# A change to a kernel

A Trainium2 kernel in raw Bass. Each change is traced through the code before it is run; then its result is given, and at the end why.

## The inputs

The reference program's inputs, by name, type and shape:

~~~text
x: float32 [4096, 256]
adj: int32 [4096, 4096]
L0_gnn_W_self: float32 [256, 256]
L0_gnn_b_self: float32 [256]
L0_gnn_W_nb: float32 [256, 256]
L0_gnn_b_nb: float32 [256]
L0_gnn_W_comb: float32 [512, 256]
L0_gnn_b_comb: float32 [256]
L0_ffn_Wg: float32 [256, 8]
L0_ffn_bg: float32 [8]
L0_ffn_W1: float32 [8, 256, 256]
L0_ffn_b1: float32 [8, 256]
L0_ffn_W2: float32 [8, 256, 256]
L0_ffn_b2: float32 [8, 256]
~~~

## The kernel

This version passes the check below. Parts that the changes do not touch are left out, as marked.

~~~python
import math
from contextlib import ExitStack
import concourse.bass as bass
from concourse import mybir
ALU = mybir.AluOpType
ACT = mybir.ActivationFunctionType
AX = mybir.AxisListType
F32 = mybir.dt.float32
F16 = mybir.dt.float16
F8 = mybir.dt.float8e4
BF16 = mybir.dt.bfloat16
I32 = mybir.dt.int32
U32 = mybir.dt.uint32
P = 128
# ... lines 15 to 17 left out
XS = 2.0 ** 11
def gnn_moe_kernel(nc, x, adj, W_self, b_self, W_nb, b_nb, W_comb, b_comb, Wg, bg, W1, b1, W2, b2, out):
    N, D = x.shape
    E, _, H = W1.shape
    NT = N // P
    B = 4
    NG = NT // B
    KT = D // P
    NQ = N // G
    TT = 2 * P
    CAP = N + TT
    ET = (2 * N + E * (TT - 1)) // TT
    EA = -(-(N - E * (TT - 1)) // TT)
    EB = ET - EA
    DUM = ET - 2 * N // TT
    ROWS = E * CAP + DUM * TT
# ... lines 34 to 45 left out
    adj_v = adj.rearrange("(b k r e) (g j) -> k e g r b j", b=G, k=NG, r=Q, e=B, g=G)
    yp_v = yp_dram[0:2 * N, :].rearrange("(k p e) d -> k p (e d)", k=NG, p=P, e=2 * B)
    with ExitStack() as ctx:
        def sb(name, shape, dt):
            return ctx.enter_context(nc.sbuf_tensor(name, shape, dt))
        def sem(name):
            return ctx.enter_context(nc.semaphore(name))
        bank = [ctx.enter_context(nc.psum_tensor(f"bank{i}", [P, 512], F32)) for i in range(8)]
# ... lines 54 to 67 stand in the diff
        rows_f = rows[:, :].rearrange("p (t d) -> p t d", t=NT)
        row32 = rows[:, :].bitcast(I32).rearrange("p (t d) -> p t d", t=NT)
        z_flat = sb("z_flat", [P, NT * (D + 1)], F16)
        z_hi = z_flat[:, :].rearrange("p (t d) -> p t d", t=NT)
        z_lo = sb("z_lo", [P, NT, D], F16)
# ... lines 73 to 75 left out
        w12 = sb("w12", [P, E, 2, 2, KT, H], F16)
        wst = sb("wst", [P, 2, KT, H], F32)
        b1c = sb("b1c", [P, E, KT], F32)
        wg_f = sb("wg_f", [P, KT, E], F32)
        wg_s = sb("wg_s", [P, 2, KT, E], F16)
        bg_bc = sb("bg_bc", [P, E], F32)
        const_bc = sb("const_bc", [P, D], F32)
# ... lines 83 to 85 left out
        ident = sb("ident", [P, P], F16)
        upper = sb("upper", [P, P], F16)
        ones = sb("ones", [P, P], F16)
        iota8 = sb("iota8", [P, E], F32)
        region = sb("region", [P, 1, E + 1], F32)
        carry = sb("carry", [P, NG], F32)
        st6 = sb("st6", [P, B, 6], F32)
        ve = sb("ve", [P, NT], F32)
# ... lines 94 to 100 stand in the diff
        rdeg = sb("rdeg", [P, 4], F32)
        tsum = xh[:, 2:4, :]
        lg = sb("lg", [P, B, E], F32)
# ... lines 104 to 107 left out
        both = sb("both", [P, B, E], F16)
        base = sb("base", [P, B + 1, E], F16)
# ... lines 110 to 119 left out
        fmx = sb("fmx", [P, 4], BF16)
# ... lines 121 to 123 left out
        fin = sb("fin", [P, 2], F32)
        scw = sb("scw", [P, 5], F32)
# ... lines 126 to 159 left out
        def cut_setup(n):
            cuts[0] += n
            assert cuts[0] <= 2 * E * KT * H
            return setup_mem[:, cuts[0] - n:cuts[0]]
        wraw = cut_setup(4 * KT * D).rearrange("p (w t n) -> p w t n", w=4, t=KT)
        wT = cut_setup(2 * KT * D).rearrange("p (w t n) -> p w t n", w=2, t=KT)
        mv = cut_setup(2 * B).rearrange("p (t n) -> p t n", t=B)
        nbx = cut_setup(NT)
        mean = cut_setup(NT)
# ... lines 169 to 174 stand in the diff
            cuts[1] += n
            assert cuts[1] <= 8 * NQ
            return ring[:, cuts[1] - n:cuts[1]]
        R = 8
        erow = cut(2 * R * RW).bitcast(F16).rearrange("p (a s n) -> p a s n", a=R, s=2)
# ... lines 180 to 182 left out
        ehl = cut(2 * TT * KT).bitcast(F16).rearrange("p (a q t n) -> p a q t n", a=2, q=2, t=KT)
# ... lines 184 to 206 left out
        etp16 = [b_[:, :].bitcast(F16) for b_ in tps]
        mask32 = [mask[:, i].rearrange("p b j -> p (b j)").bitcast(U32).rearrange("p (b k w) -> p b k w", b=G, k=NG) for i in range(2)]
        maskT32 = [maskT[:, i].bitcast(U32).rearrange("p (k b w) -> p b k w", b=G, k=NG) for i in range(4)]
        maskT8 = [maskT[:, i].rearrange("p (k m e) -> p k m e", k=NG, e=B) for i in range(4)]
        s_w, s_small, s_b12 = sem("weights_loaded"), sem("small_loaded"), sem("expert_biases_loaded")
        s_x = [sem("x0_loaded"), sem("x1_loaded"), sem("x2_loaded"), sem("x4_loaded"), sem("x6_loaded")]
        s_iot, s_b2 = sem("table_iotas"), sem("b2_loaded")
        s_io, s_cst, s_idt, s_pad = sem("iotas"), sem("constants"), sem("identity"), sem("pad_rows")
        s_wtp, s_wtc, s_fold, s_wfh, s_scw = (sem(n) for n in (
            "weights_transposed", "wT_copied", "weights_folded", "fold_hi", "fold_scales"))
        s_gi = sem("gather_indices")
# ... lines 218 to 227 stand in the diff
            "degree_chain", "acc_read", "x1_made", "stats2_chain", "variance2", "rstd2"))
        s_xh2, s_hi2, s_lo2, s_tp2, s_xT2, s_lgp = (sem(n) for n in (
            "normalised2", "hi2", "lo2", "transposed2", "transposed2_copied", "logits_product"))
        s_lg = sem("logits")
        s_rc, s_both, s_sl, s_rkp, s_slot = (sem(n) for n in ("route_chain", "one_hots", "slot_chain", "ranks", "slots"))
        s_sc = [sem("first_half_dispatched"), sem("second_half_dispatched")]
        s_ew, s_emx, s_emr, s_ech, s_es, s_eh, s_el = (sem(n) for n in (
            "expert_weights_loaded", "expert_max", "expert_max_sums", "expert_chain", "expert_scales",
            "expert_hi", "expert_lo"))
        s_tch, s_tab, s_dum = (sem(n) for n in ("table_chain", "tables", "dummies_written"))
        s_padw, s_gap, s_pow, s_eb = sem("pads_written"), sem("logit_gaps"), sem("gap_powers"), sem("power_base")
        s_er = [sem(f"expert_rows_loaded{i}") for i in range(R)]
        s_etp, s_idc, s_exT, s_ehp, s_eg, s_ehi, s_elo, s_eyp, s_ey = (sem(n) for n in (
            "e_transposed", "e_numbers_copied", "e_transposed_copied", "e_hidden_product", "e_hidden", "e_hidden_hi", "e_hidden_lo",
            "e_out_product", "e_out"))
        s_ysc = [sem(f"outputs_scattered{i}") for i in range(RY)]
        s_padr, s_yh, s_tdg, s_tps = sem("pad_places"), sem("last_half_of_pairs_loaded"), sem("table_columns"), sem("table_spread")
        s_g2, s_gt = sem("gate_steps"), sem("outputs_weighted")
        s_yl, s_o1, s_o2, s_out = [sem(f"pairs_loaded{i}") for i in range(Y)], sem("first_added"), sem("second_added"), sem("out_written")
        class Chain:
            def __init__(self, eng, s, base):
                self.eng, self.s, self.base, self.n = eng, s, base, 0
            def __call__(self, ins):
                self.n += 1
                ins.then_inc(self.s, 1)
                self.eng.wait_ge(self.s, self.base + self.n)
        def flat(a, t):
            return a[:, at(t), :].rearrange("p o n -> p (o n)")
        def spread(a, n=B):
            return a[:, :].rearrange("p (o e) -> p o e", o=1).to_broadcast((P, n, E))
        def at(t, n=1):
            return slice(t, t + n) if isinstance(t, int) else bass.ds(t, n)
# ... lines 260 to 267 stand in the diff
            run(eng, step, None, end)
        def run(eng, step, loops, end, n=B, done=0):
            for t in range(done, end):
                step(t, t, t)
        LAST_RANKS, EARLY_PE, EARLY_DVE = NT + PR - B, 1, 1
        TAB1 = EA
        def live(known, lag, total=None):
            total = NT if total is None else total
            return known is None or 0 <= known - lag < total
        def write_pad(eng, e):
# ... lines 278 to 296 stand in the diff
            for lag in lags:
                if live(known, lag, ET):
                    held[lag] = kept.get(u - lag)
                    if held[lag] is None:
                        held[lag] = eng.value_load(tab[0:1, 1, at(t - lag)], min_val=0, max_val=E - 1)
                    kept[u - lag] = held[lag]
            held["tiles"] = {j: r for j, r in kept.items() if j > u - max(lags)}
        XCUT = (0, 1, 2, 4, 6, NG)
        def load_x(eng, i, quadrants):
            a, b = XCUT[i:i + 2]
            for g in quadrants:
                eng.dma_start(x_sb[Q * g:Q * g + Q, B * a:B * b, :].rearrange("p (k e) d -> p k (e d)", e=B),
                              x_v[g, a:b].rearrange("k c n -> c k n")).then_inc(s_x[i], 16)
        def write_half(eng, h):
            eng.wait_ge(s_o2, NG + h)
            t = NT - B + h * B // 2
            for g in range(G):
                eng.dma_start(out_v[g, NG - 1, :, h * B // 2 * D:(h + 1) * B // 2 * D],
                              x_sb[Q * g:Q * g + Q, t:t + B // 2, :].rearrange("p e d -> p (e d)")).then_inc(s_out, 16)
        def apart(eng):
            eng.nop(nofuse=True)
# ... lines 318 to 332 stand in the diff
                s = 2 * (t % 2)
                if t >= 2:
                    sp.wait_ge(s_mD, t - 1)
                for g in range(G):
                    sp.dma_start(stage[Q * g:Q * g + Q, s], adj_v[t // B, t % B, g, :, 0:2, :]).then_inc(s_adj[s], 16)
            def load_expert(k):
                if k:
                    sp.wait_ge(s_el, 2 * k)
                for w, m in enumerate((W1, W2)):
                    sp.dma_start(wst[:, w], m[k].rearrange("(t p) n -> p t n", p=P)).then_inc(s_ew, 16)
            def write_dummy(i):
                q = E * CAP + i * TT
                sp.dma_start(xs_dram[q:q + TT, :].rearrange("(p s) n -> p s n", s=2),
                             pad[:, :, :].to_broadcast((P, 2, RW))).then_inc(s_dum, 16)
# ... lines 347 to 361 stand in the diff
                if t == EA:
                    sp.wait_ge(s_dum, 16 * DUM)
                    sp.wait_ge(s_padw, 16 * E)
                    sp.wait_ge(s_tab, 4)
                    sp.wait_ge(s_sc[1], 16 * NT)
                if t == R:
                    sp.wait_ge(s_padr, 1)
# ... lines 369 to 371 left out
                if t >= R:
                    sp.wait_ge(s_etp, t - R + 1)
                    sp.wait_ge(s_idc, t - R + 1)
                    apart(sp)
                row = sp.value_load(tab[0:1, 0, at(t)], min_val=0, max_val=ROWS - TT)
                sp.dma_start(erow_f[:, a], xs_dram[bass.ds(row, TT), :].rearrange("(p s) n -> p s n", s=2)).then_inc(s_er[a], 16)
                if t == R - 1:
                    sp.wait_ge(s_mm, NT)
# ... lines 380 to 409 left out
        def _(pool):
            gp = nc.gpsimd
# ... lines 412 to 431 left out
            def rstd(k):
                pool.wait_ge(s_ve, k + 1)
                gp.tensor_tensor(rs[:, at(B * k, B)], ve[:, at(B * k, B)], mhalf[:, :], ALU.pow).then_inc(s_rs, 1)
                pool.wait_ge(s_rs, k + 1)
                gp.tensor_tensor(nbx[:, at(B * k, B)], mean[:, at(B * k, B)], rs[:, at(B * k, B)], ALU.mult).then_inc(s_nb, 1)
            def gather(t):
                s = 2 * (t % 2) + 1
                if t >= 2:
                    pool.wait_ge(s_mA, t - 1)
                for b in (2, 3):
                    gp.indirect_dma_start(
                        out=stage[:, s, b - 2, :], out_offset=None, in_=adj_q[:, :],
                        in_offset=bass.IndirectOffsetOnAxis(ap=gidx[:, 0:1], axis=0),
                        element_offset=(b * NQ + t // B * P + t % B) * N).then_inc(s_adj[s], 16)
            def dispatch(t):
                pool.wait_ge(s_lo2, t + 1)
                pool.wait_ge(s_hi2, t + 1)
                pool.wait_ge(s_slot, t // B + 1)
                for c in range(2):
                    gp.indirect_dma_start(
                        out=xs_dram[:, :], out_offset=bass.IndirectOffsetOnAxis(ap=slot[:, t, c:c + 1], axis=0),
                        in_=rows_f[:, t, :], in_offset=None).then_inc(s_sc[t // (NT // 2)], 16)
            def powers_of_e(k):
                if k == 0:
# ... lines 456 to 480 stand in the diff
                    t = s - X1
                    pool.wait_ge(s_ve2, t + 1)
# ... lines 483 to 489 stand in the diff
                        dispatch(sent)
                        sent += 1
            def scatter(t):
# ... lines 493 to 495 left out
                for s in range(2):
                    gp.indirect_dma_start(
                        out=yp_dram[:, :], out_offset=bass.IndirectOffsetOnAxis(ap=enum[:, a, s:s + 1], axis=0),
                        in_=ysb[:, a, s, :], in_offset=None, bounds_check=2 * N - 1, oob_is_err=False).then_inc(s_ysc[a], 16)
            for t in range(ET):
                scatter(t)
# ... lines 502 to 512 stand in the diff
            def masks(t, u, known):
                s = 2 * (u % 2) + 1
                act.wait_ge(s_adj[s], 32 * (div(t, u, known, 0, 2) + 1))
                if known is None or known >= 2:
                    act.wait_ge(s_T, t - 1)
# ... lines 518 to 555 stand in the diff
                        act.wait_ge(s_lgp, t - LOGIT)
                    apart(act)
                    sc.copy(xT[:, :], tp2[:, :]).then_inc(s_xT2, 1)
                if live(known, NORM):
# ... lines 560 to 566 stand in the diff
            def expert_hi(k):
                act.wait_ge(s_es, k + 1)
# ... lines 569 to 575 stand in the diff
                a = j % RY
                act.wait_ge(s_ey, j + 1)
                act.wait_ge(s_idc, j + 1)
                apart(act)
                for s in range(2):
                    last = sc.activation(ysb[:, a, s, :], ysb[:, a, s, :], ACT.Copy, scale=gate[:, a, s:s + 1])
                last.then_inc(s_gt, 1)
            def expert_step(t, u, known):
# ... lines 584 to 588 left out
                for h in range(KT):
                    act.wait_ge(s_ehp, 2 * t + h + 1)
                    sc.activation(ehid[:, u % 2, h, :], hps[2 * (u % 2) + h][:, 0:TT], ACT.Gelu,
                                  bias=b1c[:, bass.ds(ex, 1), h], scale=sc1[:, bass.ds(ex, 1)]).then_inc(s_eg, 1)
# ... lines 593 to 607 left out
        def _(dve):
            v = nc.vector
            def stats_a(k):
# ... lines 611 to 619 left out
                v.tensor_scalar(ve[:, at(B * k, B)], mv[:, :, 1],
                                EPS, XS ** -2, ALU.add, ALU.mult).then_inc(s_ve, 1)
# ... lines 622 to 626 left out
            v.tensor_scalar(identf[:, :], diff[:, :], 0.0, None, ALU.is_equal).then_inc(s_idt, 1)
            v.tensor_scalar(ident[:, :], diff[:, :], 0.0, None, ALU.is_equal).then_inc(s_idt, 1)
            v.tensor_scalar(upper[:, :], diff[:, :], 0.0, None, ALU.is_gt).then_inc(s_idt, 1)
            v.memset(ones[:, :], 1.0).then_inc(s_idt, 1)
            v.memset(m100[:, :], -100.0).then_inc(s_cst, 1)
            v.memset(onesE[:, :], 1.0).then_inc(s_cst, 1)
            v.memset(z_hi[:, :, D:D + 1], 1.0).then_inc(s_cst, 1)
            v.memset(base[:, :, :], 0.0)
            v.memset(carry[:, :], 1.0).then_inc(s_cst, 1)
# ... lines 636 to 642 stand in the diff
            def masks(t, u, known):
                s = 2 * (u % 2)
                if known is None or known >= 2:
                    dve.wait_ge(s_T, t - 1)
                dve.wait_ge(s_adj[s], 64 * (div(t, u, known, 0, 2) + 1))
                apart(dve)
                v.tensor_scalar(mask[:, u % 2, 0:2, :], stage[:, s], 0.0, None, ALU.is_gt, saturate=False).then_inc(s_mD, 1)
            def mask_transpose(t, u, known):
                dve.wait_ge(s_mD, t + 1)
                dve.wait_ge(s_mA, t + 1)
# ... lines 653 to 688 stand in the diff
            ch(v.tensor_tensor(fmr[:, 0:1], fmr[:, 0:1], fmr[:, 2:3], ALU.max))
# ... lines 690 to 703 stand in the diff
                    dve.wait_ge(s_rs2, i + 1)
                    if known is None or known - NORM >= 2:
# ... lines 706 to 726 stand in the diff
                    dve.wait_ge(s_hi2, i + 1)
                    v.tensor_tensor(row16[:, at(i), D:2 * D].rearrange("p o d -> p (o d)"), xh[:, (u - NORM) % 2, :],
                                    row16[:, at(i), 0:D].rearrange("p o d -> p (o d)"), ALU.subtract).then_inc(s_lo2, 1)
                if live(known, X1):
                    dve.wait_ge(s_x1, j + 1)
                    apart(dve)
                    v.bn_stats(st6[:, r, :], flat(x_sb, j)).then_inc(s_s2, 1)
                    dve.wait_ge(s_s2, 2 * j + 1)
                    apart(dve)
# ... lines 736 to 742 stand in the diff
                    expert_max(div(t, u, known, EMAX, B))
                if u % B == ESCALE % B and live(known, ESCALE):
                    expert_scales(div(t, u, known, ESCALE, B))
                if u % B == ESPLIT % B and live(known, ESPLIT):
                    expert_lo(div(t, u, known, ESPLIT, B))
                if live(known, SCORE):
                    i = t - SCORE
                    dve.wait_ge(s_lgp, i + 1)
                    v.scalar_tensor_tensor(lg[:, (u - SCORE) % B, :], lbank[(u - SCORE) % 2][:, 0:E], scw[:, 3:4], bg_bc[:, :],
                                           ALU.mult, ALU.add).then_inc(s_lg, 1)
# ... lines 753 to 784 left out
            def choose(k):
# ... lines 786 to 790 left out
                for b_ in range(B):
                    last = v.max(top[:, b_, :], lg[:, b_, :])
                ch(last)
                v.tensor_tensor(dgap[:, :, :], top[:, :, 1:2], top[:, :, 0:1], ALU.subtract).then_inc(s_gap, 1)
                for b_ in range(B):
                    last = v.max_index(tidx[:, b_, :], top[:, b_, :], lg[:, b_, :])
# ... lines 797 to 799 left out
                for c in range(2):
                    last = v.tensor_tensor(hot[:, c], spread(iota8), tidf[:, :, c:c + 1].to_broadcast((P, B, E)), ALU.is_equal)
# ... lines 802 to 809 left out
            def slots(k):
# ... lines 811 to 823 left out
                for c in range(2):
                    last = v.tensor_tensor(pick[:, c], hot[:, c], rk[:, :, :], ALU.mult)
# ... lines 826 to 937 left out
            for h in range(2):
                dve.wait_ge(*((s_yl[Y - 1], 16 * (NG // Y)), (s_yh, 16))[h])
                t, es = NT - B + h * B // 2, slice(h * B // 2, (h + 1) * B // 2)
                xh_ = x_sb[:, t:t + B // 2, :]
                v.tensor_tensor(xh_, xh_, yin[Y - 1][:, es, 0, :], ALU.add).then_inc(s_o1, 1)
                dve.wait_ge(s_o1, NG + h)
                v.tensor_tensor(xh_, xh_, yin[Y - 1][:, es, 1, :], ALU.add).then_inc(s_o2, 1)
        @block.tensor
        def _(pe):
            mm = nc.tensor.matmul
            PARTS = ((0, 0), (1, 0), (0, 1))
            pe.wait_ge(s_idt, 1)
            pe.wait_ge(s_w, 48)
            for w in range(2):
                for kt in range(KT):
                    for dt in range(KT):
# ... lines 954 to 978 stand in the diff
                return last
            def product(out_, lhs, w, first, final):
                n = 0
                for xp, wp in PARTS:
                    for kt in range(KT):
                        last = mm(out_, lhs(xp * KT + kt), w(wp, kt), start=(first and n == 0), stop=(final and n == 3 * KT - 1))
                        n += 1
                return last
            def ranks(t, u, known):
# ... lines 988 to 1036 stand in the diff
                    j = t - PT
                    pe.wait_ge(s_lo2, j + 1)
                    if known is None or known - PT >= 1:
                        pe.wait_ge(s_xT2, j)
                    apart(pe)
                    for q in range(2 * KT):
                        last = nc.tensor.transpose(tp2[:, q * P:q * P + P],
                                                   row16[:, at(j), q * P:q * P + P].rearrange("p o d -> p (o d)"), ident[:, :])
                    last.then_inc(s_tp2, 1)
                if live(known, PL):
                    j = t - PL
                    pe.wait_ge(s_xT2, j + 1)
                    if known is None or known - PL >= 2:
                        pe.wait_ge(s_lg, j - 1)
                    product(lbank[(u - PL) % 2][:, 0:E], lambda q: xT[:, q * P:q * P + P], lambda wp, kt: wg_s[:, wp, kt, :],
# ... lines 1052 to 1058 stand in the diff
            def expert_step(t, u, known):
                if known == TAB1:
                    pe.wait_ge(s_tab, 4)
                if known == 1:
                    pe.wait_ge(s_lg, NT - 1)
                if known == 2:
                    pe.wait_ge(s_slot, NG)
                load_experts(pe, expert_of, (1, 2), t, u, known)
                if live(known, 0, ET):
                    a = u % R
                    pe.wait_ge(s_er[a], 16 * (div(t, u, known, 0, R) + 1))
                    for q in range(2 * KT):
                        for s in range(2):
                            last = nc.tensor.transpose(etp16[u % 2][:, q * TT + s * P:q * TT + s * P + P],
                                                       erow[:, a, s, q * P:q * P + P], ident[:, :])
                    last.then_inc(s_etp, 1)
                if live(known, 1, ET):
# ... lines 1076 to 1078 left out
                    for h in range(KT):
                        n = 0
                        for xp, wp in PARTS:
                            for kt in range(KT):
                                w = w12[:, bass.ds(ex, 1), 0, wp, kt, h * P:h * P + P].rearrange("p o n -> p (o n)")
                                last = mm(hps[2 * r + h][:, 0:TT], w, exT[:, r, (xp * KT + kt) * TT:(xp * KT + kt + 1) * TT],
# ... lines 1085 to 1092 left out
                if live(known, 2, ET):
# ... lines 1094 to 1098 left out
                    for s in range(2):
                        n = 0
                        for xp, wp in PARTS:
                            for kt in range(KT):
                                w = w12[:, bass.ds(ex, 1), 1, wp, kt, :].rearrange("p o n -> p (o n)")
                                last = mm(fold[r][:, s * H:s * H + H], ehl[:, r, xp, kt, s * P:s * P + P], w,
# ... lines 1105 to 1130 left out
~~~

## The check

Each version is built for the chip and then run in the instruction-level simulator with its race detector on. The run must end, and the outputs must be finite and agree with the reference within bounds. A version can fail by a data race, a semaphore race, a deadlock, NaN or inf, wrong values, a read of memory that it has not written, or a refusal by the build. The simulator fills memory that was never written with NaN and refuses most reads of bytes that still belong to an earlier tile.

## Change 1, to the kernel above

~~~diff
--- before.py
+++ after.py
@@ -54,14 +54,14 @@
         acc = bank[0:2]
         hps = bank[0:2] + bank[6:8]
         tps = bank[2:4]
-        zb = bank[4][:, 0:D]
+        ups = bank[4:8]
         tp2 = bank[5][:, 0:D].bitcast(F16)
         fold = bank[4:6]
         wps = bank[6:8]
-        cbank = bank[7]
+        cbank = bank[1]
         lbank, rbank = [bank[3], bank[6]], bank[7]
         tbank = rbank[:, B * E:B * E + E]
-        emr, fms = bank[7][:, 2 * B * E:2 * B * E + 3], bank[6][:, 0:3]
+        emr, fms = bank[2][:, 0:3], bank[0][:, 0:3]
         x_sb = sb("x_sb", [P, NT, D], F32)
         rows = sb("rows", [P, NT * RW], F32)
         row16 = rows[:, :].bitcast(F16).rearrange("p (t d) -> p t d", t=NT)
@@ -94,7 +94,6 @@
         rs = sb("rs", [P, NT], F32)
         mv2 = sb("mv2", [P, B, 2], F32)
         xh = sb("xh", [P, 4, D], F32)
-        aT = sb("aT", [P, 8 * P], F16)
         wf = sb("wf", [P, 2, KT, 2 * D], F16)
         xT = sb("xT", [P, 4 * P], F16)
         sdeg = sb("sdeg", [P, 4], F32)
@@ -169,6 +168,8 @@
         diff = cut_setup(P).bitcast(I32)
         identf = cut_setup(P)
         bbig = cut_setup(2 * KT * P).rearrange("p (w t n) -> p w t n", w=2, t=KT)
+        ZR = 8
+        zT = cut_setup(ZR * 2 * KT * P).bitcast(F16).rearrange("p (r h q n) -> p r h q n", r=ZR, h=2, q=2 * KT)
         b2_bc = z_flat[:, :].bitcast(F32)[:, 0:E * H].rearrange("p (e n) -> p e n", e=E)
         ring = stage[:, :, :, :].rearrange("p a b c -> p (a b c)").bitcast(F32)
         def cut(n):
@@ -218,10 +219,10 @@
         s_fmx, s_fmr, s_fch, s_wf, s_bb, s_cp, s_cb = (sem(n) for n in (
             "fold_max", "fold_max_sums", "fold_chain", "fold_split", "bias_spread", "const_product", "const_row"))
         s_st, s_ve, s_rs, s_nb = sem("stats_chain"), sem("variance"), sem("rstd"), sem("norm_scales")
-        s_xh, s_xhD, s_hiA, s_hiD, s_loD, s_loP = (sem(n) for n in (
-            "normalised", "normalised_by_vector", "hi_by_scalar", "hi_by_vector", "lo_by_vector", "lo_by_pool"))
-        s_agh, s_agl, s_atp, s_aev, s_zp = (sem(n) for n in (
-            "agg_hi", "agg_lo", "agg_and_self_transposed", "agg_and_self_copied", "combined_product"))
+        s_xhA, s_xhP, s_ztp, s_zth, s_ztl = (sem(n) for n in (
+            "normalised_by_scalar", "normalised_by_pool", "z_transposed", "zT_hi", "zT_lo"))
+        s_up, s_uh, s_ul, s_self, s_sfc = (sem(n) for n in (
+            "row_product", "neighbour_hi", "neighbour_lo", "self_copied", "self_and_const"))
         s_adj = [sem(f"adj_loaded{i}") for i in range(4)]
         s_mD, s_mA, s_T, s_mm = sem("mask_by_vector"), sem("mask_by_scalar"), sem("mask_transposed"), sem("neighbours_summed")
         s_dg, s_ts, s_x1, s_s2, s_ve2, s_rs2 = (sem(n) for n in (
@@ -260,8 +261,8 @@
         def div(t, u, known, lag, n):
             return (known - lag) // n if known is not None else (unroll[0] // n) * kreg[0] + (u - lag) // n
         kreg, unroll = [None], [B]
-        AGG, EVAC, X1, NORM, LOGIT, SCORE, HOT, SLOT = 3, 4, 5, 6, 7, 8, 11, 13
-        PA, PZ, PT, PL, PR = 1, 2, 4, 5, 10
+        X1, NORM, LOGIT, SCORE, HOT, SLOT = 3, 4, 5, 6, 9, 11
+        PT, PL, PR = 2, 3, 8
         EMAX, ESCALE, ESPLIT, PM = 2, 3, 4, 1
         GATE_STEPS = NT + SLOT - B + 1
         def steps(eng, step, peel, end, total=None, tail=0):
@@ -278,19 +279,14 @@
             row = eng.value_load(padrow[0:1, e:e + 1], min_val=0, max_val=ROWS - TT)
             eng.dma_start(xs_dram[bass.ds(row, TT), :].rearrange("(p s) n -> p s n", s=2),
                           pad[:, :, :].to_broadcast((P, 2, RW))).then_inc(s_padw, 16)
-        OWN = 24
+        OWN, PAIRS, AHEAD = 2 * B, NT // 2, 5
+        UNIT = 2.0 ** -19
         def z_row(t):
             return z_hi[:, at(t), 0:D].rearrange("p o d -> p (o d)")
-        def hi_made(eng, t):
-            if t < OWN:
-                eng.wait_ge(s_hiA, t + 1)
-            else:
-                eng.wait_ge(s_hiD, t - OWN + 1)
-        def lo_made(eng, t):
-            if t < OWN:
-                eng.wait_ge(s_loP, t + 1)
-            else:
-                eng.wait_ge(s_loD, t - OWN + 1)
+        def x_row(t):
+            return rows_f[:, at(t), 0:D].rearrange("p o d -> p (o d)")
+        MASK_A, MASK_D = (3, 6, 9, 12), (4, 7, 10, 13)
+        FIRST = len(MASK_A)
         def load_experts(eng, held, lags, t, u, known):
             kept = {j: r for j, r in held.get("tiles", {}).items() if u > 0}
             held["tiles"] = {}
@@ -318,15 +314,15 @@
         block = ctx.enter_context(nc.Block())
         @block.sync
         def _(sp):
-            for i in range(3):
-                load_x(sp, i, (0, 1))
+            load_x(sp, 0, (0, 1))
             for w, m in enumerate((W_self, W_nb)):
                 sp.dma_start(wraw[:, w], m.rearrange("(t p) n -> p t n", p=P)).then_inc(s_w, 16)
-            for i in range(3, len(XCUT) - 1):
-                load_x(sp, i, (0, 1))
+            sp.dma_start(wg_f[:, :, :], Wg.rearrange("(t p) n -> p t n", p=P)).then_inc(s_small, 16)
+            load_x(sp, 1, (0, 1))
             for w, b_ in enumerate((b_self, b_nb)):
                 sp.dma_start(bcol[:, w, :], b_.rearrange("(t p) -> p t", p=P), allow_slow_non_contiguous=True).then_inc(s_small, 16)
-            sp.dma_start(wg_f[:, :, :], Wg.rearrange("(t p) n -> p t n", p=P)).then_inc(s_small, 16)
+            for i in range(2, len(XCUT) - 1):
+                load_x(sp, i, (0, 1))
             sp.dma_start(const_bc[:, :], b_comb.rearrange("(o n) -> o n", o=1).to_broadcast((P, D))).then_inc(s_small, 16)
             sp.dma_start(bg_bc[:, :], bg.rearrange("(o n) -> o n", o=1).to_broadcast((P, E))).then_inc(s_small, 16)
             def load_adj(t):
@@ -347,15 +343,15 @@
             for t in range(NT):
                 if t == 2:
                     load_expert(0)
-                    sp.wait_ge(s_pad, 2)
                 if t >= 7 and t % B == 3:
                     load_expert((t - 3) // B)
                 load_adj(t)
-                if 4 <= t < 4 + DUM:
-                    write_dummy(t - 4)
             sp.wait_ge(s_tab, 2)
             sp.wait_ge(s_mA, NT)
             sp.wait_ge(s_mD, NT)
+            sp.wait_ge(s_pad, 2)
+            for i in range(DUM):
+                write_dummy(i)
             def load_rows(t):
                 if t == 0:
                     sp.wait_ge(s_sc[0], 16 * NT)
@@ -456,25 +452,40 @@
                     pool.wait_ge(s_eb, 1)
                 pool.wait_ge(s_gap, k + 1)
                 gp.tensor_tensor(egap[:, :, :], ebase[:, :, :], dgap[:, :, :], ALU.pow).then_inc(s_pow, 1)
-            def lo(t):
-                hi_made(pool, t)
-                apart(pool)
-                gp.tensor_tensor(flat(z_lo, t), xh[:, t % 4, :], z_row(t), ALU.subtract).then_inc(s_loP, 1)
-            rstd(0)
-            rstd(1)
-            for t in range(OWN):
-                if t % 3 == 0 and t // 3 + 2 < NG:
-                    rstd(t // 3 + 2)
-                lo(t)
-                if t in (7, 11):
-                    gather((7, 11).index(t))
+            def normalise(t):
+                gp.tensor_scalar(x_row(t), flat(x_sb, t), rs[:, at(t)], nbx[:, at(t)], ALU.mult, ALU.add).then_inc(s_xhP, 1)
+            def self_and_const(k):
+                if k == 0:
+                    pool.wait_ge(s_cb, 1)
+                pool.wait_ge(s_self, B * k + B)
+                gp.tensor_tensor(rows_f[:, at(B * k, B), 0:D], rows_f[:, at(B * k, B), 0:D],
+                                 const_bc[:, :].rearrange("p (o d) -> p o d", o=1).to_broadcast((P, B, D)), ALU.add).then_inc(s_sfc, 1)
+            for k in range(NG):
+                rstd(k)
+                if k >= OWN // B:
+                    pool.wait_ge(s_nb, k + 1)
+                    for t in range(B * k, B * k + B):
+                        normalise(t)
+                if k in (2, 3):
+                    gather(k - 2)
             pool.dma_start(b1c[:, :, :], b1.rearrange("e (t p) -> p e t", p=P), allow_slow_non_contiguous=True).then_inc(s_b12, 16)
-            pool.wait_ge(s_pad, 2)
+            self_and_const(0)
+            gather(2)
+            self_and_const(1)
+            self_and_const(2)
+            gather(3)
+            self_and_const(3)
+            gather(4)
+            self_and_const(4)
+            self_and_const(5)
+            gather(5)
+            self_and_const(6)
+            self_and_const(7)
             LAST_POWERS = NT + X1
             sent = 0
             for s in range(GATE_STEPS + 1):
-                if s >= 12 and s % B == 0 and s // B - 3 < NG - 1:
-                    powers_of_e(s // B - 3)
+                if s > HOT and s % B == (HOT + 1) % B and (s - HOT) // B < NG - 1:
+                    powers_of_e((s - HOT) // B)
                 if s == LAST_POWERS:
                     powers_of_e(NG - 1)
                 if 0 <= s - X1 < NT:
@@ -483,7 +494,7 @@
                     gp.tensor_tensor(rs[:, t:t + 1], ve[:, t:t + 1], mhalf[:, 0:1], ALU.pow).then_inc(s_rs2, 1)
                 if PL + 2 <= s < NT:
                     pool.wait_ge(s_lgp, s - PL - 1)
-                if s + 2 < NT:
+                if FIRST <= s < NT - 2:
                     gather(s + 2)
                 for _ in range(1 if s < NT - 2 else 2):
                     if sent < B * ((s - SLOT + (s == LAST_POWERS - 1)) // B + 1):
@@ -502,11 +513,10 @@
         @block.scalar
         def _(act):
             sc = nc.scalar
-            for i in range(3):
-                load_x(act, i, (2, 3))
+            load_x(act, 0, (2, 3))
             act.dma_start(wraw[:, 2:4].rearrange("p w t n -> p (w t) n"),
                           W_comb.rearrange("(t p) n -> p t n", p=P)).then_inc(s_w, 16)
-            for i in range(3, len(XCUT) - 1):
+            for i in range(1, len(XCUT) - 1):
                 load_x(act, i, (2, 3))
             act.wait_ge(s_cst, 1)
             sc.activation(unused[:, :], m100[:, :], ACT.Sigmoid)
@@ -518,38 +528,37 @@
                 apart(act)
                 sc.activation(mask[:, u % 2, 2:4, :], stage[:, s], ACT.Sigmoid, bias=m100[:, 0:1], scale=200.0,
                               saturate=False).then_inc(s_mA, 1)
-            for t in range(OWN + 1):
-                if t < OWN:
-                    if t >= 4:
-                        lo_made(act, t - 4)
-                    if t % B == 0:
-                        act.wait_ge(s_nb, t // B + 1)
-                    sc.activation(xh[:, t % 4, :], flat(x_sb, t), ACT.Identity, bias=nbx[:, at(t)],
-                                  scale=rs[:, at(t)]).then_inc(s_xh, 1)
-                if t:
-                    act.wait_ge(s_xh, t)
-                    sc.copy(z_row(t - 1), xh[:, (t - 1) % 4, :]).then_inc(s_hiA, 1)
-                if t == 10:
-                    for w in range(2):
-                        act.wait_ge(s_wtp, w + 1)
-                        sc.copy(wT[:, w].rearrange("p t n -> p (t n)"), wps[w][:, :]).then_inc(s_wtc, 1)
-                if t == 19:
-                    masks(0, 0, 0)
-            masks(1, 1, 1)
-            act.wait_ge(s_scw, 1)
+            def normalise(k):
+                act.wait_ge(s_nb, k + 1)
+                for t in range(B * k, B * k + B):
+                    sc.activation(x_row(t), flat(x_sb, t), ACT.Identity, bias=nbx[:, at(t)], scale=rs[:, at(t)]).then_inc(s_xhA, 1)
+            def zt_hi(i):
+                act.wait_ge(s_ztp, i + 1)
+                if i >= ZR:
+                    act.wait_ge(s_up, 2 * (i - ZR + 1))
+                sc.copy(zT[:, i % ZR, 0].rearrange("p q n -> p (q n)"), tps[i % 2][:, :]).then_inc(s_zth, 1)
+            for w in range(2):
+                act.wait_ge(s_wtp, w + 1)
+                sc.copy(wT[:, w].rearrange("p t n -> p (t n)"), wps[w][:, :]).then_inc(s_wtc, 1)
+            for k in range(OWN // B):
+                normalise(k)
+            for i in range(AHEAD - 1):
+                zt_hi(i)
+            act.wait_ge(s_scw, 2)
             for w in range(KT):
                 sc.activation(wf[:, 0, w, :], fold[w][:, :], ACT.Copy, scale=scw[:, 0:1]).then_inc(s_wfh, 1)
+            zt_hi(AHEAD - 1)
+            for i in range(PAIRS):
+                for t in (2 * i, 2 * i + 1):
+                    act.wait_ge(s_up, t + 1)
+                    sc.activation(z_row(t), ups[t % 4][:, D:2 * D], ACT.Copy, scale=UNIT).then_inc(s_uh, 1)
+                    sc.activation(x_row(t), ups[t % 4][:, 0:D], ACT.Copy, scale=scw[:, 2:3]).then_inc(s_self, 1)
+                if i + AHEAD < PAIRS:
+                    zt_hi(i + AHEAD)
+                if i in MASK_A:
+                    t = MASK_A.index(i)
+                    masks(t, t, t)
             def main_step(t, u, known):
-                if live(known, AGG):
-                    j, r = t - AGG, (u - AGG) % 4
-                    act.wait_ge(s_dg, 2 * j + 2)
-                    sc.activation(row16[:, at(j), 0:D].rearrange("p o d -> p (o d)"), acc[r % 2][:, 0:D], ACT.Copy, scale=rdeg[:, r:r + 1]).then_inc(s_agh, 1)
-                if live(known, EVAC):
-                    act.wait_ge(s_atp, t - EVAC + 1)
-                    if known is None or known - EVAC >= 1:
-                        act.wait_ge(s_zp, t - EVAC)
-                    apart(act)
-                    sc.copy(aT[:, :], etp16[0]).then_inc(s_aev, 1)
                 if live(known, LOGIT):
                     act.wait_ge(s_tp2, t - LOGIT + 1)
                     if known is None or known - LOGIT >= 1:
@@ -560,7 +569,7 @@
                     act.wait_ge(s_xh2, t - NORM + 1)
                     apart(act)
                     sc.copy(row16[:, at(t - NORM), 0:D].rearrange("p o d -> p (o d)"), xh[:, (u - NORM) % 2, :]).then_inc(s_hi2, 1)
-                if live(known, 0) and known not in (0, 1):
+                if live(known, 0) and known >= FIRST:
                     masks(t, u, known)
                 if u % B == ESPLIT % B and live(known, ESPLIT):
                     expert_hi(div(t, u, known, ESPLIT, B))
@@ -569,7 +578,6 @@
                 for w in range(2):
                     sc.activation(w12[:, at(k), w, 0].rearrange("p o t n -> p (o t n)"), wst[:, w].rearrange("p t n -> p (t n)"),
                                   ACT.Copy, scale=s12[:, w:w + 1]).then_inc(s_eh, 1)
-            act.wait_ge(s_cp, 1)
             steps(act, main_step, 3, NT + LOGIT, tail=1)
             sc.activation(unused[:, :], m100[:, :], ACT.Gelu)
             def gate_rows(j):
@@ -636,7 +644,7 @@
             dve.wait_ge(s_cst, 4)
             v.memset(carry[:, 0:1], 0.0).then_inc(s_cst, 1)
             v.memset(cmin[:, 0:1], 0.0).then_inc(s_cst, 1)
-            for k in range(NG):
+            def stats(k):
                 if k in XCUT:
                     dve.wait_ge(s_x[XCUT.index(k)], 16 * G)
                 stats_a(k)
@@ -653,36 +661,29 @@
                 if known is None or known >= 4:
                     dve.wait_ge(s_mm, t - 3)
                 v.transpose(maskT32[u % 4], mask32[u % 2]).then_inc(s_T, 1)
-            def own_row(t):
-                i, row = t - OWN, rows_f[:, t % 2, 0:D]
-                dve.wait_ge(s_nb, t // B + 1)
-                if i >= 2:
-                    dve.wait_ge(s_loD, i - 1)
-                v.tensor_scalar(row, flat(x_sb, t), rs[:, at(t)], nbx[:, at(t)], ALU.mult, ALU.add).then_inc(s_xhD, 1)
-                dve.wait_ge(s_xhD, i + 1)
-                apart(dve)
-                v.tensor_copy(z_row(t), row).then_inc(s_hiD, 1)
-                hi_made(dve, t)
-                apart(dve)
-                v.tensor_tensor(flat(z_lo, t), row, z_row(t), ALU.subtract).then_inc(s_loD, 1)
+            def zt_lo(i):
+                dve.wait_ge(s_zth, i + 1)
+                v.tensor_tensor(zT[:, i % ZR, 1].rearrange("p q n -> p (q n)"), tps[i % 2][:, :],
+                                zT[:, i % ZR, 0].rearrange("p q n -> p (q n)"), ALU.subtract).then_inc(s_ztl, 1)
+            def fold_max(t):
+                dve.wait_ge(s_fold, t + 1)
+                v.tensor_reduce(fmx[:, 2 * t:2 * t + 1], fold[t][:, :], AX.X, ALU.max, apply_absolute_value=True).then_inc(s_fmx, 1)
+            stats(0)
+            stats(1)
             dve.wait_ge(s_small, 16 * 5)
             dve.wait_ge(s_idt, 4)
             for w in range(2):
                 for t in range(KT):
                     v.tensor_scalar(bbig[:, w, t, :], ones[:, :], bcol[:, w, t:t + 1], None, ALU.mult).then_inc(s_bb, 1)
             v.tensor_reduce(fmx[:, 1:2], wg_f[:, :, :].rearrange("p t n -> p (t n)"), AX.X, ALU.max, apply_absolute_value=True).then_inc(s_fmx, 1)
-            for t in range(OWN, NT):
-                if t == OWN + 4:
-                    masks(0, 0, 0)
-                    mask_transpose(0, 0, 0)
-                own_row(t)
-            for t in range(KT):
-                dve.wait_ge(s_fold, t + 1)
-                v.tensor_reduce(fmx[:, 2 * t:2 * t + 1], fold[t][:, :], AX.X, ALU.max, apply_absolute_value=True).then_inc(s_fmx, 1)
-            masks(1, 1, 1)
-            mask_transpose(1, 1, 1)
-            dve.wait_ge(s_cp, 1)
-            v.tensor_tensor(const_bc[:, :], cbank[:, 0:D], const_bc[:, :], ALU.add).then_inc(s_cb, 1)
+            stats(2)
+            zt_lo(0)
+            zt_lo(1)
+            fold_max(0)
+            stats(3)
+            zt_lo(2)
+            fold_max(1)
+            zt_lo(3)
             dve.wait_ge(s_fmr, 1)
             ch = Chain(dve, s_fch, 0)
             ch(v.tensor_copy(fmr[:, :], fms))
@@ -690,14 +691,29 @@
             powers(ch, fp2[:, :], fin[:, :], fmr[:, 0:2])
             v.tensor_scalar(scw[:, 0:2], fin[:, :], 2.0 ** 14, None, ALU.mult).then_inc(s_scw, 1)
             v.tensor_scalar(scw[:, 2:4], fp2[:, :], 2.0 ** -14 / XS, None, ALU.mult).then_inc(s_scw, 1)
-            dve.wait_ge(s_scw, 2)
+            v.tensor_scalar(scw[:, 4:5], fin[:, 0:1], 2.0 ** 14 * XS * UNIT, None, ALU.mult).then_inc(s_scw, 1)
+            dve.wait_ge(s_scw, 3)
             v.tensor_scalar(wg_s[:, 0], wg_f[:, :, :], scw[:, 1:2], None, ALU.mult).then_inc(s_wf, 1)
             dve.wait_ge(s_wf, 1)
             v.scalar_tensor_tensor(wg_s[:, 1], wg_f[:, :, :], scw[:, 1:2], wg_s[:, 0], ALU.mult, ALU.subtract).then_inc(s_wf, 1)
             for t in range(KT):
                 dve.wait_ge(s_wfh, t + 1)
                 v.scalar_tensor_tensor(wf[:, 1, t, :], fold[t][:, :], scw[:, 0:1], wf[:, 0, t, :], ALU.mult, ALU.subtract).then_inc(s_wf, 1)
-            dve.wait_ge(s_cb, 1)
+            zt_lo(4)
+            dve.wait_ge(s_cp, 1)
+            v.tensor_tensor(const_bc[:, :], cbank[:, 0:D], const_bc[:, :], ALU.add).then_inc(s_cb, 1)
+            for i in range(PAIRS):
+                if i in (0, 2, 4, 6):
+                    stats(NG // 2 + i // 2)
+                for t in (2 * i, 2 * i + 1):
+                    dve.wait_ge(s_uh, t + 1)
+                    v.scalar_tensor_tensor(flat(z_lo, t), ups[t % 4][:, D:2 * D], UNIT, z_row(t), ALU.mult, ALU.subtract).then_inc(s_ul, 1)
+                if i + AHEAD < PAIRS:
+                    zt_lo(i + AHEAD)
+                if i in MASK_D:
+                    t = MASK_D.index(i)
+                    masks(t, t, t)
+                    mask_transpose(t, t, t)
             def main_step(t, u, known):
                 if live(known, NORM):
                     i = t - NORM
@@ -706,21 +722,15 @@
                         dve.wait_ge(s_hi2, i - 1)
                     v.tensor_scalar(xh[:, (u - NORM) % 2, :], flat(x_sb, i), mv2[:, (u - NORM) % 4, 0:1], rs[:, at(i)],
                                     ALU.subtract, ALU.mult).then_inc(s_xh2, 1)
-                if live(known, AGG):
-                    g_, p, q = t - AGG, acc[(u - AGG) % 2], (u - AGG) % 4
-                    dve.wait_ge(s_mm, g_ + 1)
-                    v.tensor_scalar(sdeg[:, q:q + 1], p[:, D:D + 1], 1.0, None, ALU.max).then_inc(s_dg, 1)
-                    dve.wait_ge(s_dg, 2 * g_ + 1)
-                    v.reciprocal(rdeg[:, q:q + 1], sdeg[:, q:q + 1]).then_inc(s_dg, 1)
                 if live(known, X1):
-                    j, r = t - X1, (u - X1) % 4
-                    dve.wait_ge(s_zp, j + 1)
-                    v.scalar_tensor_tensor(tsum[:, r % 2, :], zb, scw[:, 2:3], const_bc[:, :], ALU.mult, ALU.add).then_inc(s_ts, 1)
-                if live(known, AGG):
-                    dve.wait_ge(s_agh, g_ + 1)
-                    v.scalar_tensor_tensor(row16[:, at(g_), D:2 * D].rearrange("p o d -> p (o d)"), p[:, 0:D], rdeg[:, q:q + 1],
-                                           row16[:, at(g_), 0:D].rearrange("p o d -> p (o d)"), ALU.mult, ALU.subtract).then_inc(s_agl, 1)
-                if live(known, X1):
+                    j, r, p = t - X1, (u - X1) % 4, acc[(u - X1) % 2]
+                    dve.wait_ge(s_mm, j + 1)
+                    v.tensor_scalar(sdeg[:, r:r + 1], p[:, D:D + 1], 1.0, scw[:, 4:5], ALU.max, ALU.mult).then_inc(s_dg, 1)
+                    dve.wait_ge(s_dg, 2 * j + 1)
+                    v.reciprocal(rdeg[:, r:r + 1], sdeg[:, r:r + 1]).then_inc(s_dg, 1)
+                    dve.wait_ge(s_sfc, j // B + 1)
+                    dve.wait_ge(s_dg, 2 * j + 2)
+                    v.scalar_tensor_tensor(tsum[:, r % 2, :], p[:, 0:D], rdeg[:, r:r + 1], x_row(j), ALU.mult, ALU.add).then_inc(s_ts, 1)
                     dve.wait_ge(s_ts, j + 1)
                     v.scalar_tensor_tensor(flat(x_sb, j), tsum[:, r % 2, :], 0.0, flat(x_sb, j), ALU.max, ALU.add).then_inc(s_x1, 1)
                 if live(known, NORM):
@@ -736,7 +746,7 @@
                     v.bn_aggr(mv2[:, r, :], st6[:, r, :]).then_inc(s_s2, 1)
                     dve.wait_ge(s_s2, 2 * j + 2)
                     v.tensor_scalar(ve[:, at(j)], mv2[:, r, 1:2], EPS, XS ** -2, ALU.add, ALU.mult).then_inc(s_ve2, 1)
-                if live(known, 0) and known not in (0, 1):
+                if live(known, 0) and known >= FIRST:
                     masks(t, u, known)
                     mask_transpose(t, u, known)
                 if u % B == EMAX % B and live(known, EMAX):
@@ -954,25 +964,48 @@
                         last = nc.tensor.transpose(wps[w][:, kt * D + dt * P:kt * D + dt * P + P],
                                                    wraw[:, w, dt, kt * P:kt * P + P], identf[:, :])
                 last.then_inc(s_wtp, 1)
-            pe.wait_ge(s_wtc, 2)
-            for dt in range(KT):
+            def fold_weights(dt):
                 for w in range(2):
                     for kt in range(KT):
                         last = mm(fold[dt][:, w * D:w * D + D], wT[:, w, kt, dt * P:dt * P + P], wraw[:, 2 + w, kt, :],
                                   start=(kt == 0), stop=(kt == KT - 1))
                 last.then_inc(s_fold, 1)
+            def z_transpose(i):
+                for t in (2 * i, 2 * i + 1):
+                    if t < OWN:
+                        pe.wait_ge(s_xhA, t + 1)
+                    else:
+                        pe.wait_ge(s_xhP, t - OWN + 1)
+                if i >= 2:
+                    pe.wait_ge(s_ztl, i - 1)
+                apart(pe)
+                for t in (0, 1):
+                    for kt in range(KT):
+                        q = KT * t + kt
+                        last = nc.tensor.transpose(tps[i % 2][:, q * P:q * P + P], rows_f[:, 2 * i + t, kt * P:kt * P + P], identf[:, :])
+                last.then_inc(s_ztp, 1)
+            pe.wait_ge(s_wtc, 2)
+            fold_weights(0)
+            z_transpose(0)
+            z_transpose(1)
+            fold_weights(1)
+            z_transpose(2)
+            pe.wait_ge(s_fmx, 3)
+            pe.wait_ge(s_idt, 4)
+            mm(fms, ones[:, :], fmx[:, 0:3], start=True, stop=True).then_inc(s_fmr, 1)
+            z_transpose(3)
             pe.wait_ge(s_bb, 2 * KT)
             for w in range(2):
                 for kt in range(KT):
                     last = mm(cbank[:, 0:D], bbig[:, w, kt, :], wraw[:, 2 + w, kt, :],
                               start=(w + kt == 0), stop=(w + kt == KT))
             last.then_inc(s_cp, 1)
-            pe.wait_ge(s_idt, 4)
+            z_transpose(4)
             def neighbours(u, half, first):
                 n = NT // 2
                 for i in range(n * half, n * half + n):
                     if first:
-                        lo_made(pe, i)
+                        pe.wait_ge(s_ul, i + 1)
                     a = maskT8[u % 4][:, i // B, :, i % B]
                     mm(acc[u % 2][:, 0:D + 1], a, z_hi[:, i, :], start=(i == 0), stop=False)
                     last = mm(acc[u % 2][:, 0:D], a, z_lo[:, i, :], start=False, stop=(i == NT - 1))
@@ -988,49 +1021,22 @@
                 if u % B == PR % B and live(known, PR):
                     k = div(t, u, known, PR, B)
                     pe.wait_ge(s_both, k + 1)
-                    pe.wait_ge(s_es, k + 3 if known is None else min(k + 3, E))
                     mm(rbank[:, 0:B * E], upper[:, :], both[:, :, :].rearrange("p b e -> p (b e)"), start=True, stop=False)
                     mm(rbank[:, 0:B * E], ones[:, :], base[:, 0:B, :].rearrange("p b e -> p (b e)"), start=False, stop=True)
                     mm(tbank, ones[:, :], base[:, B, :], start=True, stop=True).then_inc(s_rkp, 1)
             def main_step(t, u, known):
-                if known == 1:
-                    pe.wait_ge(s_fmx, 3)
-                    mm(fms, ones[:, :], fmx[:, 0:3], start=True, stop=True).then_inc(s_fmr, 1)
                 if live(known, 0):
                     pe.wait_ge(s_T, t + 1)
                     if known is None or known >= 2:
-                        pe.wait_ge(s_agl, t - 1)
+                        pe.wait_ge(s_ts, t - 1)
                     apart(pe)
                     neighbours(u, 0, known == 0)
                 if known == PM + 1 or u % B == PM and PM < known < NT + PM:
                     k = div(t, u, known, PM, B)
                     pe.wait_ge(s_emx, k + 1)
-                    if known is None or known - PM >= 3 * B:
-                        pe.wait_ge(s_slot, k - 2)
                     mm(emr, ones[:, :], emx[:, 0:3], start=True, stop=True).then_inc(s_emr, 1)
                 if live(known, 0):
                     neighbours(u, 1, known == 0).then_inc(s_mm, 1)
-                if live(known, PZ):
-                    j = t - PZ
-                    if known == PZ:
-                        pe.wait_ge(s_wf, KT + 2)
-                    pe.wait_ge(s_aev, j + 1)
-                    if known is None or known - PZ >= 1:
-                        pe.wait_ge(s_ts, j)
-                    product(zb, lambda q: aT[:, (2 * KT + q) * P:(2 * KT + q) * P + P], lambda wp, kt: wf[:, wp, kt, 0:D], True, False)
-                    product(zb, lambda q: aT[:, q * P:q * P + P], lambda wp, kt: wf[:, wp, kt, D:2 * D], False, True).then_inc(s_zp, 1)
-                if live(known, PA):
-                    j = t - PA
-                    pe.wait_ge(s_agl, j + 1)
-                    if known is None or known - PA >= 1:
-                        pe.wait_ge(s_aev, j)
-                    apart(pe)
-                    for q in range(2 * KT):
-                        nc.tensor.transpose(etp16[0][:, q * P:q * P + P], row16[:, at(j), q * P:q * P + P].rearrange("p o d -> p (o d)"), ident[:, :])
-                    for q in range(2 * KT):
-                        z = (z_hi, z_lo)[q // KT][:, at(j), q % KT * P:q % KT * P + P].rearrange("p o d -> p (o d)")
-                        last = nc.tensor.transpose(etp16[0][:, (2 * KT + q) * P:(2 * KT + q) * P + P], z, ident[:, :])
-                    last.then_inc(s_atp, 1)
                 if t >= NT:
                     ranks(t, u, known)
                 if live(known, PT):
@@ -1052,7 +1058,18 @@
                             True, True).then_inc(s_lgp, 1)
                 if t < NT:
                     ranks(t, u, known)
-            pe.wait_ge(s_idt, 2)
+            pe.wait_ge(s_wf, KT + 2)
+            for i in range(PAIRS):
+                for t in (2 * i, 2 * i + 1):
+                    if t % 2 == 0:
+                        pe.wait_ge(s_ztl, i + 1)
+                    if t >= 4:
+                        pe.wait_ge(s_ul, t - 3)
+                        pe.wait_ge(s_self, t - 3)
+                    product(ups[t % 4][:, :], lambda q: zT[:, i % ZR, q // KT, t % 2 * KT + q % KT, :],
+                            lambda wp, kt: wf[:, wp, kt, :], True, True).then_inc(s_up, 1)
+                if i + AHEAD < PAIRS:
+                    z_transpose(i + AHEAD)
             pe.wait_ge(s_cst, 6)
             steps(pe, main_step, 3, LAST_RANKS)
             expert_of = {}
~~~

### Trace

1. The diff, in its order:
 - Banks: `zb` goes; `ups = bank[4:8]`, `cbank` bank 1, `emr` bank 2, `fms` bank 0.
 - `aT` goes; `zT`, 8 slots, is cut from `setup_mem`.
 - Semaphores are renamed: `s_xhA`, `s_xhP`, `s_ztp`, `s_zth`, `s_ztl`, `s_up`, `s_uh`, `s_ul`, `s_self`, `s_sfc`.
 - Lags: X1 3, NORM 4, LOGIT 5, SCORE 6, HOT 9, SLOT 11; PT 2, PL 3, PR 8.
 - SP: load order, later `s_pad` wait and dummies.
 - Pool: normalises rows 8 to 31, adds `const_bc` to self rows, gathers 0 to 5 early.
 - ACT and DVE: `zt_hi`/`zt_lo`, evacuation of `ups`, masks 0 to 3 early, a shorter `main_step`.
 - PE: fp32 `z_transpose`, one product per row before the neighbour sum, shorter `main_step`, two rank/`emr` guards removed.

2. Space and shapes. The printed shapes fit D = H = 256, KT = 2, E = 8, NT = 32, NG = 8. The cut limit is 2·8·2·256 = 8192 words. Cuts: 2048 + 1024 + 8 + 32 + 32 + 128 + 128 + 512 = 3912, then `zT` 8·2·2·128 = 4096, total 8008. It fits; as fp16, 8192 elements match r8·h2·q4·n128. Each `ups` product is 512 fp32, exactly one bank.

3. Does `setup_mem` overlap `w12`? The limit equals the size of `w12` in words, so probably. ACT splits experts only in `main_step`, after `act.wait_ge(s_up, t + 1)` reached 32, which covers every PE read of `zT`, `wraw`, `bbig` and `identf`. The removed `act.wait_ge(s_cp, 1)` is covered by the same in-order PE stream.

4. Prologue progress. PE: fold 0, z0, z1, fold 1, z2 (`s_ztl` >= 1), `fms` (`s_fmx` >= 3), z3 (>= 2), `cbank`, z4 (>= 3). DVE: stats 0 to 2, lo 0, lo 1, max 0, stats 3, lo 2, max 1, lo 3, then `s_fmr`. `s_fmx` = 3 needs lo 2, hence z2, which PE issued before its wait. ACT runs hi 0 to 3 before `s_scw`, so lo 3 is served. z4 needs rows 8 and 9 from Pool, which need stats 2. Hi 4 follows the fold splits and lo 4 follows it. No cycle.

5. Pair loop. Pair 0 issues z5 (rows 10 and 11, Pool k = 2). Pair 3 issues z8 (row 16, stats 4 from DVE pair 0). Pair 9 issues z14 (row 28, stats 7 from pair 6). Pair 10 issues z15; later pairs issue none. `zt_hi(8)` waits `s_up` >= 2, so slot 0 was consumed; `zt_lo(8)` inherits that through `s_zth`. Reuse of `tps[i % 2]` waits `s_ztl` >= i − 1, and lo i−2 itself followed hi i−2.

6. `ups` reuse. Rows 0 and 1 enter banks 4 and 5 after `s_wf` >= 4: two increments from `wg_s`, two from `wf` lo, each after `s_wfh`. Rows 2 and 3 enter banks 6 and 7 after `s_wtc` 2. Row 4 waits `s_ul` 1 and `s_self` 1. Row 31 waits 28 of each, covering row 27, the previous user of bank 7.

7. Early masks. ACT makes masks after pairs 3, 6, 9, 12; DVE after 4, 7, 10, 13. Mask 2 on ACT needs `s_T` >= 1 (DVE pair 4) and gather 2. Pool issues gather 2 after rows up to 31 (stats 7, DVE pair 6), `s_self` 4 and `s_mA` 1. Gather 3 needs `s_self` 12 (pair 5) and `s_mA` 2 (pair 6). Gather 5 needs `s_mA` 4 (pair 12). The loop continues with gather 6 at s = 4 and ends with 31 at s = 29. Each is available.

8. Row memory. `x_row(t)` is overwritten by ACT's self product only after `s_up` t+1, after the transposes. Pool adds the constant after `s_self` 4k+4 and `s_cb`; DVE reads after `s_sfc`. The fp16 hi and lo parts overwrite the same bytes after X1 of that row. Did dropping Pool's `s_pad` wait expose the dispatch? The writers of `pad` are in lines left out. Nothing printed shows a Pool read of them before a wait, so no fault can be drawn.

9. Main lags. Group k has its last score at 4k+3+6 = 4k+9, the HOT step. Ranks on PE at 4k+8 wait for DVE step 4k+9, which needs only products up to PE step 4k+6. Slots come at 4k+11, for k = 6 one step earlier. Powers begin at s = 10 for k = 0 and reach k = 6 at 34, then LAST_POWERS = 35. `acc` reuse at step t waits `s_ts` t−1, row t−2, made at DVE step t+1 before its masks. Its needs are from earlier PE steps. No cycle.

10. Bank users in main. `emr` is alone in bank 2, ranks in bank 7, so the removed guards have no shared bank to protect. `tps` was drained before `s_ztl` 16. `fms` and `cbank` were read by DVE long before its `s_T` increments; the Trainium skill states strict FIFO for VectorE. The last self copies precede later ACT increments that PE awaits. Expert bank 2 starts after `s_el` 16, bank 3 after `s_both` 8 and `s_lg` 31.

11. Values. With z scaled by XS and weights by 2^14·fin, `UNIT` = 2^-19 gives neighbour rows under fp16's limit. `sdeg = max(deg,1)·fin·2^14·XS·UNIT` inverts that scale exactly. Columns D:2D are the neighbour half, as before. `s_scw` waits of 2 and 3 match three increments.

12. Shared reads: after `s_uh` t+1, DVE reads `ups[t % 4][:, D:2D]` while ACT reads `ups[t % 4][:, 0:D]` for self. Nothing orders these. The Trainium skill's PSUM page says two engines reading one bank and quadrant together collide on silicon. Both accesses are reads of disjoint columns, so neither can change the other's bytes; no data race of values exists. Whether the simulator's detector counts read against read is not settled by the printed lines.

13. Forecast. Dependencies, reuse, space and scales close. The riskiest new access is the concurrent ACT and DVE read of one `ups` bank. The later overwrite is closed by the `s_ul` and `s_self` waits at t−3, but the overlap of the two reads stays open. A pass is somewhat more likely; a bank conflict is the alternative.

Verdict before the run: it passes the check (chance of passing: 60 in 100).

### Result

The version failed with a data race.

~~~text
PsumBankConflict: PSUM bank conflict (core 0): DVE READ(bank4) and the earlier Activation READ(bank4) both use PSUM bank 4, partitions 0-31, and nothing orders them: the earlier instruction is Activation instruction #31 and engine DVE is only synchronized with Activation instructions through #30.
Prior Instruction I-2192 : ACT Activation out=[dt.float32@rows_set:[[8320, 128], [1, 256]]] in=[dt.float32@bank4_set:[[512, 128], [1, 256]], 0, dt.float32@scw_set+2:[[5, 128], [1, 1]], 0] func=ActivationFunctionType.Copy  update:S[self_copied]++1
Current Instruction I-4384 : DVE TensorScalarPtr wait:S[neighbour_hi]>=1 out=[dt.float16@z_lo_set:[[8192, 128], [1, 256]]] in=[dt.float32@bank4_set+256:[[512, 128], [1, 256]], 0.0000019073486328125, dt.float16@z_flat_set:[[8224, 128], [1, 256]]] op0=AluOpType.mult reverse0=False op1=AluOpType.subtract reverse1=False apply_transpose=False is_tensor_scalar_addr=False is_scalar_tensor_tensor=True is_tensor_tensor_scan=False negate_second_output=False  update:S[neighbour_lo]++1
~~~

## Trying a fix

Step 12 found this. Activation #31, `update:S[self_copied]`, reads bank4 columns 0 to 255. The DVE line reads bank4+256 on `neighbour_hi` >= 1 alone, covering Activation through #30. Disjoint columns do not excuse it: two engines' reads of one bank and quadrant need order.

~~~diff
--- before.py
+++ after.py
@@ -708,4 +708,5 @@
                 for t in (2 * i, 2 * i + 1):
                     dve.wait_ge(s_uh, t + 1)
+                    dve.wait_ge(s_self, t + 1)
                     v.scalar_tensor_tensor(flat(z_lo, t), ups[t % 4][:, D:2 * D], UNIT, z_row(t), ALU.mult, ALU.subtract).then_inc(s_ul, 1)
                 if i + AHEAD < PAIRS:
~~~

With `s_self` >= t + 1, both ACT reads of `ups[t % 4]` end before DVE reads it, for all 32 rows; reuse by PE already waits for `s_ul` and `s_self`. ACT's self copy needs nothing from that DVE read, so no cycle appears. The `tps` and `fold` reads are already ordered. The first fault may hide others: the dropped `s_pad` wait of Pool rests on left-out lines, and the later bank handovers have not yet run. Chance of passing: 72 in 100.

The patched version passed the check.

The run confirms that the added wait on `s_self` clears the reported conflict and brings no deadlock; the patched version was not run on a chip. The patch cures the fault: each `ups` bank is read by ACT twice and only then by DVE. It gives up the overlap of `neighbour_lo` with the same row's self copy, which is the forbidden access itself. The `s_uh` wait above it is now redundant, since ACT raises `s_self` later. The `s_pad` risk in the forecast was a guess at left-out lines, and no fault showed there.

## Why change 1 failed

The deciding rule, on the PSUM page of the Trainium skill and enforced by the run, covers two engines in one bank and quadrant, reads against reads included. Before the change, `zb` was read by DVE alone. The `acc` banks had both readers, but ACT waited for `s_dg` and DVE for `s_agh` before its next read of the bank. A chip is open to harm: measured ScalarE and VectorE reads that overlapped, disjoint columns included, raised `PSUM_COLLISION` and mostly returned wrong data.

The trace in hindsight. Step 12 named the exact pair and then let it go with "neither can change the other's bytes; no data race of values exists". That contradicts the PSUM page which the same step cites: colliding readers mostly get wrong data, because the bank is the shared resource. The result shows that the detector does count two reads of one bank, so that point deserved more weight than an open question.

Step 6 tested `ups` only for PE's overwrite, and not the readers against each other. The pass of the patched version bears out its `s_ul` and `s_self` waits for that overwrite; what was missing was an order between the two readers. Step 13 ranked this certain lack of ordering below a pass.

Step 11's statement that neighbour rows stay under fp16's limit was asserted without a derivation from printed lines.

To carry over. When a change packs two results into one PSUM bank and lets ScalarE and VectorE evacuate them, order every two accesses that different engines make to one bank and quadrant, reads against reads and disjoint columns included; a semaphore raised by the first read does not cover a second read of that bank by the same engine.
